# # Reordered start-up, new issue points for the down projection, and a skewed quantise for the last half unit

A Trainium2 kernel in raw Bass, reviewed for correctness before it was run.

## The reference

~~~python
import numpy as np
import jax
import jax.numpy as jnp
def _softmax(x, axis=-1):
    return jax.nn.softmax(x, axis=axis)
def _gelu(x):
    return jax.nn.gelu(x, approximate=True)
def _silu(x):
    return jax.nn.silu(x)
def _sigmoid(x):
    return jax.nn.sigmoid(x)
def _layernorm(x, axis=-1, eps=1e-05):
    m = jnp.mean(x, axis=axis, keepdims=True)
    v = jnp.var(x, axis=axis, keepdims=True)
    return (x - m) / jnp.sqrt(v + eps)
def _scatter_add(tgt, idx, src, axis=0):
    return tgt.at[idx].add(src)
def _segment_sum(src, seg, n):
    return jax.ops.segment_sum(src, seg, n)
kernel_name = 'mk_cond_seq_d1_seqx_r2_18eb6f'
def setup_inputs(seed: int=0):
    np.random.seed(seed)
    _w = jnp.asarray
    def _rec_inputs():
        import jax
        import jax.numpy as jnp
        _rk = jax.random.key(seed)
        x = -0.0003929 + 0.9999 * jax.random.normal(jax.random.fold_in(_rk, 1), (8, 512, 512), jnp.float32)
        _lenS = 512 - jax.random.randint(jax.random.fold_in(_rk, 7), (8,), 0, max(1, 512 // 4) + 1, jnp.int32)
        _lenS2 = 512 - jax.random.randint(jax.random.fold_in(_rk, 8), (8,), 0, max(1, 512 // 4) + 1, jnp.int32)
        cond_256 = -0.0209273 + 1.04763 * jax.random.normal(jax.random.fold_in(_rk, 11), (8, 128), jnp.float32)
        return (x, cond_256)
    x, cond_256 = _rec_inputs()
    def _L0_cond_setup():
        import jax, jax.numpy as jnp
        import numpy as np
        EPS = 1e-06
        def act_quant(x):
            scale = 127.0 / jnp.clip(jnp.max(jnp.abs(x), axis=-1, keepdims=True), 1e-05, None)
            return jnp.clip(jnp.round(x * scale), -128.0, 127.0) / scale
        def weight_quant(w):
            scale = 1.0 / jnp.clip(jnp.mean(jnp.abs(w)), 1e-05, None)
            return jnp.clip(jnp.round(w * scale), -1.0, 1.0) / scale
        key = jax.random.key(seed)
        k0, k1, k2, k3, k4 = jax.random.split(key, 5)
        B, S, D, FF, C = (4, 2048, 512, 2048, 128)
        return {'x': jax.random.normal(k0, (B, S, D), jnp.float32), 'cond': jax.random.normal(k1, (B, C), jnp.float32), 'norm_w': jax.random.normal(k2, (D, C), jnp.float32) * 0.02, 'up_w': jax.random.normal(k3, (2 * FF, D), jnp.float32) * 0.02, 'down_w': jax.random.normal(k4, (D, FF), jnp.float32) * 0.02}
    _L0_cond_all = _L0_cond_setup()
    _L0_cond_in = {k: v for k, v in _L0_cond_all.items() if k in ('norm_w', 'up_w', 'down_w')}
    del _L0_cond_all
    return {'x': x, 'cond_256': cond_256, 'L0_cond_norm_w': _L0_cond_in['norm_w'], 'L0_cond_up_w': _L0_cond_in['up_w'], 'L0_cond_down_w': _L0_cond_in['down_w']}
def reference(x, cond_256, L0_cond_norm_w, L0_cond_up_w, L0_cond_down_w):
    import jax
    import jax.numpy as jnp
    def _L0_cond_ref(x, cond, norm_w, up_w, down_w):
        import jax, jax.numpy as jnp
        import numpy as np
        EPS = 1e-06
        def act_quant(x):
            scale = 127.0 / jnp.clip(jnp.max(jnp.abs(x), axis=-1, keepdims=True), 1e-05, None)
            return jnp.clip(jnp.round(x * scale), -128.0, 127.0) / scale
        def weight_quant(w):
            scale = 1.0 / jnp.clip(jnp.mean(jnp.abs(w)), 1e-05, None)
            return jnp.clip(jnp.round(w * scale), -1.0, 1.0) / scale
        scale = cond @ norm_w.T + 1.0
        ms = jnp.mean(x * x, axis=-1, keepdims=True)
        h = x * (scale[:, None, :] * jax.lax.rsqrt(ms + EPS))
        u = h @ up_w.T
        val, gate = jnp.split(u, 2, axis=-1)
        h = val * jax.nn.gelu(gate, approximate=False)
        hq = h + jax.lax.stop_gradient(act_quant(h) - h)
        wq = down_w + jax.lax.stop_gradient(weight_quant(down_w) - down_w)
        y = hq @ wq.T
        return y + x
    x = _L0_cond_ref(x, cond_256, L0_cond_norm_w, L0_cond_up_w, L0_cond_down_w)
    return x
_drawn_inputs = setup_inputs
def setup_inputs(seed=0):
    import zlib
    import numpy as np
    out = dict(_drawn_inputs(seed))
    spreads = {}
    factors = {}
    for name, (base, spread) in spreads.items():
        noise = np.random.default_rng([zlib.crc32(name.encode()), seed]).standard_normal(out[name].shape)
        drawn = base * np.exp(spread * noise) if base else spread * noise
        out[name] = jnp.asarray(drawn.astype(out[name].dtype))
    for name, factor in factors.items():
        out[name] = (out[name] * factor).astype(out[name].dtype)
    return out
~~~

## The kernel before

This version passed the check below.

~~~python
import concourse.bass as bass
from concourse import mybir
from contextlib import ExitStack
def gated_ffn_program(nc, x, cond, norm_w, up_w, down_w, out):
    F32, F16, I32 = mybir.dt.float32, mybir.dt.float16, mybir.dt.int32
    ALU, ACT, AX = mybir.AluOpType, mybir.ActivationFunctionType, mybir.AxisListType
    P = nc.NUM_PARTITIONS
    B, T, D = x.shape
    C = cond.shape[1]
    FF = down_w.shape[1]
    KT = D // P
    TT = T // P
    FT = FF // P
    VG = 2
    LAST = B - 1
    MAGIC = 1.5 * 2.0 ** 23
    EXPONENT = 0x7F800000
    TINY = 2.0 ** -100
    W_GAIN = 2.0 ** 13
    H_GAIN = 2.0 ** 9
    RMS_EPS = 1e-6
    QMAX, QMIN, QEPS = 127.0, -128.0, 1e-5
    EARLY = 4
    PAIRS = FT // 2
    QUANT_FROM = 0
    PAIR_ORDER = [(EARLY // 2 + i) % PAIRS for i in range(PAIRS)]
    XPREP_AT = {4 + k: k for k in range(KT)}
    DOWN_AFTER = {8: 0, 10: 1, 12: 2, 14: 3}
    DOWN_AFTER_HALF = {8: 0, 11: 1}
    MAX_GROUPS = [(0, 4), (4, 4), (8, 4), (12, 3), (15, 1)]
    MAX_OPS = 2 * len(MAX_GROUPS) - 1
    MAX_AFTER = {s + n - 1: j for j, (s, n) in enumerate(MAX_GROUPS)}
    WSTAGE = 3
    SQUARES_0 = {0: (0, 1), 1: (2, 3)}
    RMS_0, NORMALISE_0 = 2, 3
    XPREP_AT_0 = {4 + k: k for k in range(KT)}
    DW_LOAD = {k: k for k in range(KT)}
    DW_SUM = {2 + k: k for k in range(KT)}
    DW_TOTAL = 6
    DW_SCALE = {7: 0, 9: 1, 11: 2, 12: 3}
    DW_ROUND = {8: 0, 10: 1, 12: 2, 13: 3}
    DW_T = {9: 0, 11: 1, 13: 2, 14: 3}
    x_v = x.rearrange("b (t p) d -> b p t d", p=P)
    out_v = out.rearrange("b (t p) d -> b p t d", p=P)
    up_v = up_w.rearrange("(v s p) d -> s p v d", v=VG, p=P)
    dw_v = down_w.rearrange("(k p) f -> k p f", p=P)
    ctx = ExitStack()
    with ctx:
        def sb(name, shape, dt):
            return ctx.enter_context(nc.sbuf_tensor(name, shape, dt))
        def pb(name):
            return ctx.enter_context(nc.psum_tensor(name, [P, 512], F32))
        def sem(name):
            return ctx.enter_context(nc.semaphore(name))
        wT = sb("wT", [P, FT, VG, 2 * KT * P], F16)
        dT = sb("dT", [P, FT, D], F16)
        h = sb("h", [P, (FT + EARLY) * T], F32)
        q = sb("q", [P, FT * T], F16)
        xT = sb("xT", [P, 2 * 2 * KT * T], F16)
        xin = sb("xin", [P, TT, D], F32)
        xres = sb("xres", [P, 2, D], F32)
        g = sb("g", [P, 2, T], F32)
        m = sb("m", [P, T], F32)
        mpart = sb("mpart", [P, T], F32)
        junk = sb("junk", [P, FF], F16)
        ident = sb("ident", [P, P], F32)
        ident16 = sb("ident16", [P, P], F16)
        ones = sb("ones", [P, P], F32)
        c_w = sb("c_w", [P, FT * VG], F32)
        inv_w = sb("inv_w", [P, FT * VG], F32)
        c_all = sb("c_all", [P, B * FT * VG], F32)
        c_b = sb("c_b", [P, B], F32)
        inv_b = sb("inv_b", [P, B], F32)
        scl = sb("scl", [P, KT * B], F32)
        bmax = sb("bmax", [P, B], F32)
        brow = sb("brow", [B, 1], F32)
        ss, ms, neg_half, r_pow, r_a, r_b, rstd, amax, amax_inv, qscale, dq = [
            sb(n, [P, TT], F32) for n in
            "ss ms neg_half r_pow r_a r_b rstd amax amax_inv qscale dq".split()]
        dwsum = sb("dwsum", [P, KT], F32)
        dwmean, sw, mdq = [sb(n, [P, 1], F32) for n in ("dwmean", "sw", "mdq")]
        wst = sb("wst", [P, WSTAGE, VG, D], F32)
        whl = sb("whl", [P, 2, VG, 2 * D], F16)
        ystage = whl[:, 0, :, :].rearrange("p v n -> p (v n)").bitcast(F32).rearrange("p (a d) -> p a d", a=2)
        dw2 = sb("dw2", [P, FF], F32)
        q32 = q[:, :].bitcast(F32)
        dw = [q32[:, 0:FF], q32[:, FF:2 * FF], dw2[:, :], h[:, FT * T:(FT + EARLY) * T]]
        ytail = wst[:, :, :, :].rearrange("p a v d -> p (a v) d")[:, 0:TT, :]
        tern = xres[:, :, :].rearrange("p a d -> p (a d)").bitcast(F16)
        nw = h[:, (FT - 1) * T:FT * T].rearrange("p (k c) -> p k c", k=KT)
        nwT = h[:, (FT - 2) * T:(FT - 1) * T].rearrange("p (k c) -> p k c", k=KT)
        cnd = h[0:B, (FT - 3) * T:(FT - 3) * T + C]
        cndT = h[:, (FT - 4) * T:(FT - 4) * T + B]
        class Unit:
            def __init__(self, b, i, t, n):
                self.b, self.i, self.tiles, self.cols = b, i, range(t, t + n), slice(t * P, (t + n) * P)
                self.first = isinstance(i, int) and i == 0
        def whole(b):
            return Unit(b, b, 0, TT)
        HALF_A = Unit(LAST, LAST, 0, TT // 2)
        HALF_B = Unit(LAST, LAST + 1, TT // 2, TT // 2)
        def dw_out(k, half):
            return dT[:, half * PAIRS:(half + 1) * PAIRS, k * P:(k + 1) * P], \
                X[:, :].bitcast(F16).rearrange("p (f d) -> p f d", d=P)
        def h_tiles(u, s, n):
            at = s * T + (u.b % 2 * FT * T if s < EARLY else 0)
            return h[:, bass.ds(at, n * T)].rearrange("p (n t) -> p n t", t=T)[:, :, u.cols]
        def xT_tile(b, part, k, cols=slice(0, T)):
            at = b % 2 * (2 * KT * T) + ((part * KT + k) * T + cols.start)
            return xT[:, bass.ds(at, cols.stop - cols.start)]
        def c_of(b, s, v):
            return c_all[:, bass.ds(b * (FT * VG) + (s * VG + v), 1)]
        def scl_of(b, k):
            return scl[:, bass.ds(b + k * B, 1)]
        def x_block(ap, b):
            return ap[b] if isinstance(b, int) else ap[bass.ds(b, 1)].rearrange("o p t d -> p (o t) d")
        def x_tile(ap, b, t):
            return ap[b, :, t, :] if isinstance(b, int) else ap[bass.ds(b, 1), :, t, :].rearrange("o p d -> p (o d)")
        V = [pb("V0"), pb("V1")]
        G = [pb("G0"), pb("G1")]
        X = pb("X")
        S = pb("S")
        Y = [pb("Y0"), pb("Y1")]
        WB = [S, Y[0], Y[1]]
        X0 = [X, V[1], G[1], Y[1]]
        consts_ready = sem("consts_ready")
        ident_steps = sem("ident_steps")
        cond_loaded = sem("cond_loaded")
        condT_psum = sem("condT_psum")
        condT_ready = sem("condT_ready")
        scl_psum = sem("scl_psum")
        scl_steps = sem("scl_steps")
        bmaxT_psum = sem("bmaxT_psum")
        bmax_psum = sem("bmax_psum")
        scl_ready = sem("scl_ready")
        x0_loaded = [sem(f"x0_loaded{t}") for t in range(TT)]
        x_loaded = sem("x_loaded")
        squares_ready = sem("squares_ready")
        ms_ready = sem("ms_ready")
        pow_ready = sem("pow_ready")
        newton_steps = sem("newton_steps")
        rstd_ready = sem("rstd_ready")
        xn_ready = sem("xn_ready")
        xT_psum = sem("xT_psum")
        xhi_ready = sem("xhi_ready")
        xlo_ready = sem("xlo_ready")
        w_loaded = [sem(f"w_loaded{i}") for i in range(WSTAGE)]
        w_steps = sem("w_steps")
        w_scale_ready = sem("w_scale_ready")
        whi_ready = sem("whi_ready")
        wlo_ready = sem("wlo_ready")
        wT_psum = sem("wT_psum")
        wT_ready = sem("wT_ready")
        c_ready = sem("c_ready")
        dw_loaded = [sem(f"dw_loaded{i}") for i in range(KT)]
        dw_sums = sem("dw_sums")
        dw_total_psum = sem("dw_total_psum")
        dw_steps = sem("dw_steps")
        dw_scale_ready = sem("dw_scale_ready")
        dw_scaled = sem("dw_scaled")
        dw_clipped = sem("dw_clipped")
        dw_rounded = sem("dw_rounded")
        dT_psum = sem("dT_psum")
        dT_ready = sem("dT_ready")
        gate_ready = sem("gate_ready")
        val_ready = sem("val_ready")
        gelu_done = sem("gelu_done")
        h_ready = sem("h_ready")
        max_ready = sem("max_ready")
        amaxT_psum = sem("amaxT_psum")
        amax_steps = sem("amax_steps")
        qscale_ready = sem("qscale_ready")
        dq_ready = sem("dq_ready")
        qscale_psum = sem("qscale_psum")
        q_scaled = sem("q_scaled")
        q_clipped = sem("q_clipped")
        q_ready = sem("q_ready")
        y_psum = sem("y_psum")
        y_done = sem("y_done")
        xres_loaded = [sem(f"xres_loaded{i}") for i in range(2)]
        ystage_free = [sem(f"ystage_free{i}") for i in range(2)]
        tail_stored = sem("tail_stored")
        block = ctx.enter_context(nc.Block())
        @block.sync
        def _(sp):
            def load_w(p):
                if p >= WSTAGE:
                    sp.wait_ge(wlo_ready, VG * (p - WSTAGE + 1))
                sp.dma_start(wst[:, p % WSTAGE], up_v[p]).then_inc(w_loaded[p % WSTAGE], 16)
            def load_x(b):
                sp.dma_start(xin[:, :, :], x_block(x_v, b)).then_inc(x_loaded, 16)
            def load_xres(b, t):
                sp.dma_start(xres[:, t % 2, :], x_tile(x_v, b, t)).then_inc(xres_loaded[t % 2], 16)
            def results(b):
                load_xres(b, 0)
                load_xres(b, 1)
                for t in range(TT):
                    sp.wait_ge(y_done, TT * b + (t + 1))
                    sp.dma_start(x_tile(out_v, b, t), ystage[:, t % 2, :]).then_inc(ystage_free[t % 2], 16)
                    if t + 2 < TT:
                        load_xres(b, t + 2)
            load_w(0)
            for t in range(TT):
                sp.dma_start(xin[:, t, :], x_tile(x_v, 0, t)).then_inc(x0_loaded[t], 16)
            for p in range(1, WSTAGE):
                load_w(p)
            sp.wait_ge(xT_psum, KT)
            load_x(1)
            for s in range(FT):
                if s + WSTAGE < FT:
                    load_w(s + WSTAGE)
                if s in DW_LOAD:
                    k = DW_LOAD[s]
                    sp.dma_start(dw[k], dw_v[k]).then_inc(dw_loaded[k], 16)
            sp.wait_ge(dT_psum, 2 * KT)
            with sp.Fori(1, LAST) as b:
                sp.wait_ge(xT_psum, KT * b + KT)
                load_x(b + 1)
                results(b - 1)
            sp.wait_ge(xT_psum, KT * B)
            load_x(LAST)
            results(LAST - 1)
            for t in range(TT):
                sp.wait_ge(y_done, TT * LAST + t + 1)
                sp.dma_start(out_v[LAST, :, t, :], ytail[:, t, :]).then_inc(tail_stored, 16)
            for i in range(2):
                sp.wait_ge(ystage_free[i], 16 + 16 * LAST * TT // 2)
            sp.wait_ge(tail_stored, 16 * TT)
        @block.gpsimd
        def _(pool):
            pool.memset(ident[:, :], 0.0).then_inc(ident_steps, 1)
            pool.memset(ones[:, :], 1.0)
            pool.memset(neg_half[:, :], -0.5)
            pool.wait_ge(ident_steps, 1)
            pool.affine_select(out=ident[:, :], in_=ident[:, :], compare_op=ALU.not_equal, fill=1.0,
                               base=0, pattern=[[-1, P]], channel_multiplier=1).then_inc(ident_steps, 1)
            pool.wait_ge(ident_steps, 2)
            pool.tensor_copy(ident16[:, :], ident[:, :]).then_inc(consts_ready, 1)
            def rsqrt(b):
                pool.wait_ge(ms_ready, b + 1)
                pool.tensor_tensor(r_pow[:, :], ms[:, :], neg_half[:, :], ALU.pow).then_inc(pow_ready, 1)
            rsqrt(0)
            with pool.Fori(1, B) as b:
                rsqrt(b)
        @block.scalar
        def _(act):
            act.dma_start(cnd, cond).then_inc(cond_loaded, 16)
            act.dma_start(nw, norm_w.rearrange("(k p) c -> p k c", p=P)).then_inc(cond_loaded, 16)
            act.preload_act_table(ACT.Gelu)
            def squares(b, tiles=range(TT)):
                if isinstance(b, int) and b == 0:
                    pass
                else:
                    act.wait_ge(x_loaded, 16 * b)
                for t in tiles:
                    if isinstance(b, int) and b == 0:
                        act.wait_ge(x0_loaded[t], 16)
                    sq = act.activation(junk[:, t * D:(t + 1) * D], xin[:, t, :], ACT.Square, accum_out=ss[:, t:t + 1])
                if TT - 1 in tiles:
                    sq.then_inc(squares_ready, 1)
            def normalise(b):
                act.wait_ge(rstd_ready, b + 1)
                for t in range(TT):
                    act.activation(xin[:, t, :], xin[:, t, :], ACT.Copy, scale=rstd[:, t:t + 1])\
                       .then_inc(xn_ready, 1)
            def x_high(b, k, bank=X):
                act.wait_ge(xT_psum, KT * b + (k + 1))
                act.activation(xT_tile(b, 0, k), bank[:, :], ACT.Copy, scale=scl_of(b, k)).then_inc(xhi_ready, 1)
            def w_high(p):
                act.wait_ge(w_scale_ready, p + 1)
                if p >= 2:
                    act.wait_ge(wT_psum, VG * (p - 1))
                for v in (1, 0):
                    act.activation(whl[:, p % 2, v, 0:D], wst[:, p % WSTAGE, v, :], ACT.Copy,
                                   scale=inv_w[:, VG * p + v:VG * p + v + 1]).then_inc(whi_ready, 1)
            def w_out(p, v):
                n = VG * p + (1 - v)
                act.wait_ge(wT_psum, n + 1)
                act.activation(wT[:, p, v, :], WB[n % 3][:, :].bitcast(F16), ACT.Copy).then_inc(wT_ready, 1)
            def gelu(u, s):
                act.wait_ge(gate_ready, FT * u.i + (s + 1))
                if not u.first or s >= 2:
                    act.wait_ge(h_ready, FT * u.i + (s - 1))
                act.activation(g[:, s % 2, u.cols], G[s % 2][:, u.cols], ACT.Gelu, scale=c_of(u.b, s, 1))\
                   .then_inc(gelu_done, 1)
            w_high(0)
            squares(0)
            w_out(0, 1)
            w_out(0, 0)
            w_high(1)
            act.wait_ge(scl_ready, 1)
            for k in range(KT):
                x_high(0, k, X0[k])
            for s in range(FT):
                if s + 2 < FT:
                    w_high(s + 2)
                act.wait_ge(c_ready, s + 1)
                gelu(whole(0), s)
                if s + 1 < FT:
                    w_out(s + 1, 1)
                if s in SQUARES_0:
                    squares(1, SQUARES_0[s])
                if s in DW_SUM:
                    k = DW_SUM[s]
                    act.wait_ge(dw_loaded[k], 16)
                    if k == 0:
                        act.wait_ge(squares_ready, 2)
                    else:
                        act.wait_ge(dw_sums, k)
                    act.activation(junk[:, :], dw[k], ACT.Abs, accum_out=dwsum[:, k:k + 1]).then_inc(dw_sums, 1)
                if s in DW_SCALE:
                    k = DW_SCALE[s]
                    act.wait_ge(dw_scale_ready, 1)
                    act.activation(dw[k], dw[k], ACT.Copy, scale=sw[:, 0:1]).then_inc(dw_scaled, 1)
                if s + 1 < FT:
                    w_out(s + 1, 0)
                if s in DW_T:
                    n = 2 * DW_T[s] + 2
                    act.wait_ge(dT_psum, n)
                    act.activation(*dw_out(DW_T[s], 1), ACT.Copy).then_inc(dT_ready, 1)
                if s in XPREP_AT_0:
                    x_high(1, XPREP_AT_0[s])
            act.wait_ge(c_ready, FT + 1)
            with act.Fori(1, LAST) as b:
                for s in range(FT):
                    gelu(whole(b), s)
                    if s == 0:
                        squares(b + 1)
                    if s == 3:
                        normalise(b + 1)
                    if s in XPREP_AT:
                        x_high(b + 1, XPREP_AT[s])
            for u in (HALF_A, HALF_B):
                for s in range(FT):
                    gelu(u, s)
        @block.vector
        def _(dve):
            def rms(b):
                dve.wait_ge(squares_ready, b + 1)
                dve.tensor_scalar(ms[:, :], ss[:, :], 1.0 / D, RMS_EPS, ALU.mult, ALU.add).then_inc(ms_ready, 1)
            def refine(b):
                dve.wait_ge(pow_ready, b + 1)
                dve.tensor_tensor(r_a[:, :], r_pow[:, :], r_pow[:, :], ALU.mult).then_inc(newton_steps, 1)
                dve.wait_ge(newton_steps, 3 * b + 1)
                dve.tensor_tensor(r_b[:, :], r_a[:, :], ms[:, :], ALU.mult).then_inc(newton_steps, 1)
                dve.wait_ge(newton_steps, 3 * b + 2)
                dve.tensor_scalar(r_a[:, :], r_b[:, :], -0.5, 1.5, ALU.mult, ALU.add).then_inc(newton_steps, 1)
                dve.wait_ge(newton_steps, 3 * b + 3)
                dve.tensor_tensor(rstd[:, :], r_pow[:, :], r_a[:, :], ALU.mult).then_inc(rstd_ready, 1)
            def normalise(b):
                dve.wait_ge(rstd_ready, b + 1)
                for t in range(TT):
                    dve.tensor_scalar(xin[:, t, :], xin[:, t, :], rstd[:, t:t + 1], None, ALU.mult).then_inc(xn_ready, 1)
            def x_low(b, k, bank=X):
                dve.wait_ge(xhi_ready, KT * b + (k + 1))
                dve.scalar_tensor_tensor(out=xT_tile(b, 1, k), in0=bank[:, :], scalar=scl_of(b, k),
                                         in1=xT_tile(b, 0, k), op0=ALU.mult, op1=ALU.subtract)\
                   .then_inc(xlo_ready, 1)
            def w_scale(p):
                pair = slice(VG * p, VG * p + VG)
                dve.wait_ge(w_loaded[p % WSTAGE], 16 * (p // WSTAGE + 1))
                dve.tensor_reduce(inv_w[:, pair], wst[:, p % WSTAGE, :, :], AX.X, ALU.max,
                                  apply_absolute_value=True).then_inc(w_steps, 1)
                dve.wait_ge(w_steps, 3 * p + 1)
                dve.tensor_scalar(c_w[:, pair], inv_w[:, pair], TINY, 1.0 / W_GAIN, ALU.max, ALU.mult)\
                   .then_inc(w_steps, 1)
                dve.wait_ge(w_steps, 3 * p + 2)
                dve.tensor_scalar(c_w[:, pair].bitcast(I32), c_w[:, pair].bitcast(I32), EXPONENT, None,
                                  ALU.bitwise_and).then_inc(w_steps, 1)
                dve.wait_ge(w_steps, 3 * p + 3)
                dve.reciprocal(inv_w[:, pair], c_w[:, pair]).then_inc(w_scale_ready, 1)
            def w_low(p):
                for i, v in enumerate((1, 0)):
                    dve.wait_ge(whi_ready, VG * p + i + 1)
                    dve.scalar_tensor_tensor(out=whl[:, p % 2, v, D:2 * D], in0=wst[:, p % WSTAGE, v, :],
                                             scalar=inv_w[:, VG * p + v:VG * p + v + 1],
                                             in1=whl[:, p % 2, v, 0:D], op0=ALU.mult, op1=ALU.subtract)\
                       .then_inc(wlo_ready, 1)
            def c_first(p):
                pair = slice(VG * p, VG * p + VG)
                dve.tensor_scalar(c_all[:, pair], c_w[:, pair], c_b[:, 0:1], None, ALU.mult).then_inc(c_ready, 1)
            def hidden(u, s):
                n = FT * u.i + (s + 1)
                dve.wait_ge(val_ready, n)
                dve.wait_ge(gelu_done, n)
                dve.scalar_tensor_tensor(out=h_tiles(u, s, 1).rearrange("p n t -> p (n t)"), in0=V[s % 2][:, u.cols],
                                         scalar=c_of(u.b, s, 0), in1=g[:, s % 2, u.cols],
                                         op0=ALU.mult, op1=ALU.mult).then_inc(h_ready, 1)
                if s in MAX_AFTER:
                    largest(u, MAX_AFTER[s])
            def largest(u, j):
                s, n = MAX_GROUPS[j]
                into = mpart if j > 0 else m
                dve.wait_ge(h_ready, FT * u.i + (s + n))
                if j == 0 and not u.first:
                    dve.wait_ge(amaxT_psum, u.i)
                    dve.memset(mpart[:, 0:1], 0.0)
                dve.tensor_reduce(into[:, u.cols], h_tiles(u, s, n).rearrange("p n t -> p t n"), AX.X, ALU.max,
                                  apply_absolute_value=True).then_inc(max_ready, 1)
                if j > 0:
                    dve.wait_ge(max_ready, MAX_OPS * u.i + 2 * j)
                    dve.tensor_tensor(m[:, u.cols], m[:, u.cols], mpart[:, u.cols], ALU.max).then_inc(max_ready, 1)
            def quant_scale(u):
                t = slice(u.tiles.start, u.tiles.stop)
                dve.wait_ge(amaxT_psum, u.i + 1)
                dve.tensor_reduce(qscale[:, t], X[:, u.cols].rearrange("p (t f) -> p t f", f=P), AX.X, ALU.max)\
                   .then_inc(amax_steps, 1)
                dve.wait_ge(amax_steps, 3 * u.i + 1)
                dve.tensor_scalar(amax[:, t], qscale[:, t], QEPS, None, ALU.max).then_inc(amax_steps, 1)
                dve.wait_ge(amax_steps, 3 * u.i + 2)
                dve.reciprocal(amax_inv[:, t], amax[:, t]).then_inc(amax_steps, 1)
                dve.wait_ge(amax_steps, 3 * u.i + 3)
                dve.tensor_scalar(qscale[:, t], amax_inv[:, t], QMAX, None, ALU.mult).then_inc(qscale_ready, 1)
                dve.tensor_scalar(dq[:, t], amax[:, t], mdq[:, 0:1], None, ALU.mult).then_inc(dq_ready, 1)
            def quantise(u, i):
                s = 2 * PAIR_ORDER[i]
                n = PAIRS * u.i + (i + 1)
                pair = h_tiles(u, s, 2)
                dve.wait_ge(qscale_psum, u.i + 1)
                dve.tensor_tensor(pair, pair, S[:, u.cols].unsqueeze(1).to_broadcast([P, 2, len(u.tiles) * P]),
                                  ALU.mult).then_inc(q_scaled, 1)
                dve.wait_ge(q_scaled, n)
                dve.tensor_scalar(pair, pair, QMAX, QMIN, ALU.min, ALU.max).then_inc(q_clipped, 1)
                dve.wait_ge(q_clipped, n)
                dve.tensor_scalar(q[:, s * T:(s + 2) * T].rearrange("p (n t) -> p n t", t=T)[:, :, u.cols], pair,
                                  MAGIC, MAGIC, ALU.add, ALU.subtract).then_inc(q_ready, 1)
            def y_out(u, t, bank, res, stage):
                dve.wait_ge(dq_ready, u.i + 1)
                dve.wait_ge(y_psum, TT * u.b + (t + 1))
                dve.scalar_tensor_tensor(out=stage, in0=bank[:, :], scalar=dq[:, t:t + 1], in1=res,
                                         op0=ALU.mult, op1=ALU.add).then_inc(y_done, 1)
            def behind(prev, s):
                if s < PAIRS:
                    quantise(prev, s)
                after = DOWN_AFTER if len(prev.tiles) == TT else DOWN_AFTER_HALF
                if s - 1 in after:
                    t = after[s - 1]
                    if prev is HALF_A:
                        y_out(prev, t, Y[t % 2], xin[:, t, :], ytail[:, t, :])
                    else:
                        use = 32 * prev.b + 16 * (t // 2 + 1)
                        dve.wait_ge(xres_loaded[t % 2], use)
                        dve.wait_ge(ystage_free[t % 2], use)
                        y_out(prev, t, Y[t % 2], xres[:, t % 2, :], ystage[:, t % 2, :])
            for i in range(2):
                dve.memset(dq[:, i:i + 1], 0.0).then_inc(ystage_free[i], 16)
            w_scale(0)
            dve.wait_ge(condT_psum, 1)
            dve.tensor_copy(nwT, G[0][:, :].rearrange("p (k c) -> p k c", k=KT))
            dve.tensor_copy(cndT, V[0][:, 0:B]).then_inc(condT_ready, 1)
            w_low(0)
            dve.wait_ge(scl_psum, 1)
            dve.tensor_scalar(scl[:, :], G[1][:, 0:KT * B], 1.0, None, ALU.add).then_inc(scl_steps, 1)
            dve.wait_ge(scl_steps, 1)
            dve.tensor_reduce(bmax[:, :], scl[:, :].rearrange("p (k b) -> p b k", b=B), AX.X, ALU.max,
                              apply_absolute_value=True).then_inc(scl_steps, 1)
            rms(0)
            dve.wait_ge(bmaxT_psum, 1)
            dve.tensor_reduce(brow[:, :], V[1][0:B, 0:P], AX.X, ALU.max).then_inc(scl_steps, 1)
            refine(0)
            normalise(0)
            dve.wait_ge(bmax_psum, 1)
            dve.tensor_scalar(c_b[:, :], V[0][:, 0:B], TINY, 1.0 / H_GAIN, ALU.max, ALU.mult).then_inc(scl_steps, 1)
            dve.wait_ge(scl_steps, 4)
            dve.tensor_scalar(c_b[:, :].bitcast(I32), c_b[:, :].bitcast(I32), EXPONENT, None, ALU.bitwise_and)\
               .then_inc(scl_steps, 1)
            dve.wait_ge(scl_steps, 5)
            dve.reciprocal(inv_b[:, :], c_b[:, :]).then_inc(scl_steps, 1)
            dve.wait_ge(scl_steps, 6)
            dve.tensor_tensor(scl[:, :].rearrange("p (k b) -> p k b", b=B), scl[:, :].rearrange("p (k b) -> p k b", b=B),
                              inv_b[:, :].unsqueeze(1).to_broadcast([P, KT, B]), ALU.mult).then_inc(scl_ready, 1)
            dve.wait_ge(scl_ready, 1)
            w_scale(1)
            for k in range(KT):
                x_low(0, k, X0[k])
            c_first(0)
            w_low(1)
            w_scale(2)
            def down_mean():
                dve.wait_ge(dw_total_psum, 1)
                dve.tensor_reduce(dwmean[:, :], X[:, 0:KT], AX.X, ALU.add).then_inc(dw_steps, 1)
                dve.wait_ge(dw_steps, 1)
                dve.tensor_scalar(dwmean[:, :], dwmean[:, :], 1.0 / (D * FF), QEPS, ALU.mult, ALU.max)\
                   .then_inc(dw_steps, 1)
                dve.wait_ge(dw_steps, 2)
                dve.reciprocal(sw[:, :], dwmean[:, :]).then_inc(dw_scale_ready, 1)
                dve.tensor_scalar(mdq[:, :], dwmean[:, :], 1.0 / QMAX, None, ALU.mult).then_inc(dw_steps, 1)
            def down_round(k):
                dve.wait_ge(dw_scaled, k + 1)
                dve.tensor_scalar(dw[k], dw[k], 1.0, -1.0, ALU.min, ALU.max).then_inc(dw_clipped, 1)
                dve.wait_ge(dw_clipped, k + 1)
                if k > 0:
                    dve.wait_ge(dT_psum, 2 * k)
                dve.tensor_scalar(tern, dw[k], MAGIC, MAGIC, ALU.add, ALU.subtract).then_inc(dw_rounded, 1)
            for s in range(FT):
                if s + 2 < FT:
                    w_low(s + 2)
                if s + 3 < FT:
                    w_scale(s + 3)
                if s + 1 < FT:
                    c_first(s + 1)
                if s == DW_TOTAL:
                    down_mean()
                if s in DW_T:
                    dve.wait_ge(dT_psum, 2 * DW_T[s] + 1)
                    dve.tensor_copy(*dw_out(DW_T[s], 0)).then_inc(dT_ready, 1)
                hidden(whole(0), s)
                if s == RMS_0:
                    rms(1)
                if s == NORMALISE_0:
                    refine(1)
                    normalise(1)
                if s in XPREP_AT_0:
                    x_low(1, XPREP_AT_0[s])
                if s in DW_ROUND:
                    down_round(DW_ROUND[s])
            dve.wait_ge(gelu_done, FT)
            dve.tensor_tensor(c_all[:, :].rearrange("p (b n) -> p b n", b=B),
                              c_w[:, :].unsqueeze(1).to_broadcast([P, B, FT * VG]),
                              c_b[:, :].unsqueeze(2).to_broadcast([P, B, FT * VG]), ALU.mult).then_inc(c_ready, 1)
            dve.wait_ge(c_ready, FT + 1)
            with dve.Fori(1, LAST) as b:
                quant_scale(whole(b - 1))
                for s in range(FT):
                    hidden(whole(b), s)
                    if s == 1:
                        rms(b + 1)
                    if s == 2:
                        refine(b + 1)
                    if s in XPREP_AT:
                        x_low(b + 1, XPREP_AT[s])
                    behind(whole(b - 1), s)
            for prev, u in ((whole(LAST - 1), HALF_A), (HALF_A, HALF_B)):
                quant_scale(prev)
                if prev is HALF_A:
                    dve.wait_ge(x_loaded, 16 * B)
                for s in range(FT):
                    hidden(u, s)
                    behind(prev, s)
            quant_scale(HALF_B)
            for i in range(PAIRS):
                quantise(HALF_B, i)
            for t in HALF_B.tiles:
                y_out(HALF_B, t, V[t % 2], xin[:, t, :], ytail[:, t, :])
        @block.tensor
        def _(pe):
            def transpose_x(b, k, bank=X):
                if k == 0:
                    pe.wait_ge(xn_ready, TT * b + TT)
                if bank is X and not (isinstance(b, int) and b == 0):
                    pe.wait_ge(xlo_ready, KT * b + k)
                for t in range(TT):
                    tr = pe.transpose(bank[:, t * P:(t + 1) * P], xin[:, t, k * P:(k + 1) * P], ident[:, :])
                tr.then_inc(xT_psum, 1)
            def transpose_w(p, v):
                n = VG * p + (1 - v)
                pe.wait_ge(wlo_ready, n + 1)
                if n >= 3:
                    pe.wait_ge(wT_ready, n - 2)
                bank = WB[n % 3][:, :].bitcast(F16)
                for j in range(2 * KT):
                    tr = pe.transpose(bank[:, j * P:(j + 1) * P], whl[:, p % 2, v, j * P:(j + 1) * P], ident16[:, :])
                tr.then_inc(wT_psum, 1)
            def transpose_dw(k, half):
                pe.wait_ge(dw_rounded, k + 1)
                if k == 0 and half == 0:
                    pe.wait_ge(xlo_ready, 2 * KT)
                else:
                    pe.wait_ge(dT_ready, 2 * k + half)
                for j in range(PAIRS):
                    tr = pe.transpose(X[:, :].bitcast(F16)[:, j * P:(j + 1) * P],
                                      tern[:, (half * PAIRS + j) * P:(half * PAIRS + j + 1) * P], ident16[:, :])
                tr.then_inc(dT_psum, 1)
            def up(u, s, v):
                bank, done, free = (G[s % 2], gate_ready, gelu_done) if v else (V[s % 2], val_ready, h_ready)
                if not u.first or s >= 2:
                    pe.wait_ge(free, FT * u.i + (s - 1))
                for k in range(KT):
                    if u.first and s == 0 and v:
                        pe.wait_ge(xlo_ready, k + 1)
                    high = wT[:, s, v, k * P:(k + 1) * P]
                    low = wT[:, s, v, (KT + k) * P:(KT + k + 1) * P]
                    pe.matmul(bank[:, u.cols], high, xT_tile(u.b, 0, k, u.cols), start=(k == 0), stop=False)
                    pe.matmul(bank[:, u.cols], high, xT_tile(u.b, 1, k, u.cols), start=False, stop=False)
                    mm = pe.matmul(bank[:, u.cols], low, xT_tile(u.b, 0, k, u.cols), start=False, stop=(k == KT - 1))
                mm.then_inc(done, 1)
            def transpose_max(u):
                pe.wait_ge(max_ready, MAX_OPS * u.i + MAX_OPS)
                pe.wait_ge(xlo_ready, KT * u.b + KT)
                for t in u.tiles:
                    tr = pe.transpose(X[:, t * P:(t + 1) * P], m[:, t * P:(t + 1) * P], ident[:, :])
                tr.then_inc(amaxT_psum, 1)
            def spread_scale(u):
                pe.wait_ge(qscale_ready, u.i + 1)
                for t in u.tiles:
                    tr = pe.transpose(S[:, t * P:(t + 1) * P], qscale[:, t:t + 1].to_broadcast([P, P]), ident[:, :])
                tr.then_inc(qscale_psum, 1)
            def down(u, t, bank, steps, first, last):
                for s in steps:
                    mm = pe.matmul(bank[:, :], q[:, s * T + t * P:s * T + (t + 1) * P], dT[:, s, :],
                                   start=(s == first), stop=(s == last))
                if last in steps:
                    mm.then_inc(y_psum, 1)
            def behind(prev, s):
                if s == 0:
                    spread_scale(prev)
                after = DOWN_AFTER if len(prev.tiles) == TT else DOWN_AFTER_HALF
                if s in after:
                    t = after[s]
                    pe.wait_ge(q_ready, PAIRS * prev.i + PAIRS)
                    if t >= 2:
                        pe.wait_ge(y_done, TT * prev.b + (t - 1))
                    down(prev, t, Y[t % 2], range(FT), 0, FT - 1)
            pe.wait_ge(consts_ready, 1)
            pe.wait_ge(cond_loaded, 32)
            for k in range(KT):
                pe.transpose(G[0][:, k * P:(k + 1) * P], nw[:, k, :], ident[:, :])
            pe.transpose(V[0][:, 0:B], cnd, ident[0:B, 0:B]).then_inc(condT_psum, 1)
            pe.wait_ge(condT_ready, 1)
            for k in range(KT):
                mm = pe.matmul(G[1][:, k * B:(k + 1) * B], nwT[:, k, :], cndT, start=True, stop=True)
            mm.then_inc(scl_psum, 1)
            transpose_w(0, 1)
            transpose_w(0, 0)
            pe.wait_ge(scl_steps, 2)
            pe.transpose(V[1][0:B, 0:P], bmax[:, :], ident[:, :]).then_inc(bmaxT_psum, 1)
            pe.wait_ge(scl_steps, 3)
            pe.transpose(V[0][:, 0:B], brow[:, :].to_broadcast([B, P]), ident[0:B, 0:B]).then_inc(bmax_psum, 1)
            for k in range(KT):
                transpose_x(0, k, X0[k])
            for s in range(FT):
                for v in (1, 0):
                    pe.wait_ge(wT_ready, VG * s + 2 - v)
                    up(whole(0), s, v)
                    if s + 1 < FT:
                        transpose_w(s + 1, v)
                    if s in DW_T:
                        transpose_dw(DW_T[s], 1 - v)
                    if s == DW_TOTAL and v:
                        pe.wait_ge(dw_sums, KT)
                        pe.wait_ge(xlo_ready, KT + 2)
                        pe.matmul(X[:, 0:KT], ones[:, :], dwsum[:, :], start=True, stop=True).then_inc(dw_total_psum, 1)
                if s == DW_TOTAL:
                    pe.wait_ge(dw_scale_ready, 1)
                if s in XPREP_AT_0:
                    transpose_x(1, XPREP_AT_0[s])
            pe.wait_ge(wT_ready, VG * FT)
            pe.wait_ge(dT_ready, 2 * KT)
            with pe.Fori(1, LAST) as b:
                pe.wait_ge(xlo_ready, KT * b + KT)
                for s in range(FT):
                    up(whole(b), s, 1)
                    if s == 0:
                        transpose_max(whole(b - 1))
                    up(whole(b), s, 0)
                    if s in XPREP_AT:
                        transpose_x(b + 1, XPREP_AT[s])
                    behind(whole(b - 1), s)
            pe.wait_ge(xlo_ready, KT * B)
            for prev, u in ((whole(LAST - 1), HALF_A), (HALF_A, HALF_B)):
                for s in range(FT):
                    up(u, s, 1)
                    if s == 0:
                        transpose_max(prev)
                    up(u, s, 0)
                    behind(prev, s)
            transpose_max(HALF_B)
            spread_scale(HALF_B)
            for i in range(PAIRS):
                pe.wait_ge(q_ready, PAIRS * HALF_B.i + i + 1)
                s = 2 * PAIR_ORDER[i]
                for t in HALF_B.tiles:
                    down(HALF_B, t, V[t % 2], (s, s + 1), 2 * PAIR_ORDER[0], 2 * PAIR_ORDER[-1] + 1)
_INS = ["x", "cond_256", "L0_cond_norm_w", "L0_cond_up_w", "L0_cond_down_w"]
_OUTS = [((8, 512, 512), "float32")]
def kernel(**inputs):
    import numpy as _np
    import concourse.bacc as _bacc
    from concourse import mybir as _mybir
    from concourse.bass_utils import run_bass_kernel_spmd as _run
    nc = _bacc.Bacc("TRN2", target_bir_lowering=False, num_devices=1)
    arrays, args = {}, []
    for name in _INS:
        a = _np.ascontiguousarray(inputs[name])
        arrays[f"in_{name}_dram"] = a
        args.append(nc.dram_tensor(f"in_{name}_dram", a.shape, _mybir.dt.from_np(a.dtype), kind="ExternalInput").ap())
    for i, (shape, dtype) in enumerate(_OUTS):
        dt = _mybir.dt.from_np(_np.dtype(dtype))
        args.append(nc.dram_tensor(f"out_{i}_dram", shape, dt, kind="ExternalOutput").ap())
    gated_ffn_program(nc, *args)
    r = _run(nc, [arrays], core_ids=[0])
    return r.results[0]["out_0_dram"]
~~~

## The change

The change shortens the start and the tail of the gated FFN kernel. The norm weight load moves to the sync queue with its own semaphore. The prologue on scalar, vector and tensor is reordered so that the conditioning chain and the first x tiles get through sooner. The down projection of the previous batch is issued at later steps, with separate tables for the loop and for each of the two tail halves. Quantisation is split into scale, clip and round, so that the last half unit can overlap the three across pairs instead of waiting on itself.

~~~diff
--- before.py
+++ after.py
@@ -24,10 +24,11 @@
     PAIRS = FT // 2
     QUANT_FROM = 0
     PAIR_ORDER = [(EARLY // 2 + i) % PAIRS for i in range(PAIRS)]
     XPREP_AT = {4 + k: k for k in range(KT)}
-    DOWN_AFTER = {8: 0, 10: 1, 12: 2, 14: 3}
-    DOWN_AFTER_HALF = {8: 0, 11: 1}
+    DOWN_AFTER = {9: 0, 11: 1, 13: 2, 14: 3}
+    DOWN_AFTER_IN_A = {11: 0, 12: 1, 13: 2, 14: 3}
+    DOWN_AFTER_IN_B = {9: 0, 11: 1}
     MAX_GROUPS = [(0, 4), (4, 4), (8, 4), (12, 3), (15, 1)]
     MAX_OPS = 2 * len(MAX_GROUPS) - 1
     MAX_AFTER = {s + n - 1: j for j, (s, n) in enumerate(MAX_GROUPS)}
     WSTAGE = 3
@@ -96,8 +97,12 @@
                 self.b, self.i, self.tiles, self.cols = b, i, range(t, t + n), slice(t * P, (t + n) * P)
                 self.first = isinstance(i, int) and i == 0
         def whole(b):
             return Unit(b, b, 0, TT)
+        def down_after(prev):
+            if isinstance(prev.i, int):
+                return DOWN_AFTER_IN_B if prev is HALF_A else DOWN_AFTER_IN_A
+            return DOWN_AFTER
         HALF_A = Unit(LAST, LAST, 0, TT // 2)
         HALF_B = Unit(LAST, LAST + 1, TT // 2, TT // 2)
         def dw_out(k, half):
             return dT[:, half * PAIRS:(half + 1) * PAIRS, k * P:(k + 1) * P], \
@@ -125,8 +130,9 @@
         X0 = [X, V[1], G[1], Y[1]]
         consts_ready = sem("consts_ready")
         ident_steps = sem("ident_steps")
         cond_loaded = sem("cond_loaded")
+        norm_w_loaded = sem("norm_w_loaded")
         condT_psum = sem("condT_psum")
         condT_ready = sem("condT_ready")
         scl_psum = sem("scl_psum")
         scl_steps = sem("scl_steps")
@@ -198,8 +204,9 @@
                     sp.wait_ge(y_done, TT * b + (t + 1))
                     sp.dma_start(x_tile(out_v, b, t), ystage[:, t % 2, :]).then_inc(ystage_free[t % 2], 16)
                     if t + 2 < TT:
                         load_xres(b, t + 2)
+            sp.dma_start(nw, norm_w.rearrange("(k p) c -> p k c", p=P)).then_inc(norm_w_loaded, 16)
             load_w(0)
             for t in range(TT):
                 sp.dma_start(xin[:, t, :], x_tile(x_v, 0, t)).then_inc(x0_loaded[t], 16)
             for p in range(1, WSTAGE):
@@ -244,9 +251,8 @@
                 rsqrt(b)
         @block.scalar
         def _(act):
             act.dma_start(cnd, cond).then_inc(cond_loaded, 16)
-            act.dma_start(nw, norm_w.rearrange("(k p) c -> p k c", p=P)).then_inc(cond_loaded, 16)
             act.preload_act_table(ACT.Gelu)
             def squares(b, tiles=range(TT)):
                 if isinstance(b, int) and b == 0:
                     pass
@@ -265,13 +271,13 @@
                        .then_inc(xn_ready, 1)
             def x_high(b, k, bank=X):
                 act.wait_ge(xT_psum, KT * b + (k + 1))
                 act.activation(xT_tile(b, 0, k), bank[:, :], ACT.Copy, scale=scl_of(b, k)).then_inc(xhi_ready, 1)
-            def w_high(p):
+            def w_high(p, parts=(1, 0)):
                 act.wait_ge(w_scale_ready, p + 1)
                 if p >= 2:
                     act.wait_ge(wT_psum, VG * (p - 1))
-                for v in (1, 0):
+                for v in parts:
                     act.activation(whl[:, p % 2, v, 0:D], wst[:, p % WSTAGE, v, :], ACT.Copy,
                                    scale=inv_w[:, VG * p + v:VG * p + v + 1]).then_inc(whi_ready, 1)
             def w_out(p, v):
                 n = VG * p + (1 - v)
@@ -282,16 +288,18 @@
                 if not u.first or s >= 2:
                     act.wait_ge(h_ready, FT * u.i + (s - 1))
                 act.activation(g[:, s % 2, u.cols], G[s % 2][:, u.cols], ACT.Gelu, scale=c_of(u.b, s, 1))\
                    .then_inc(gelu_done, 1)
-            w_high(0)
-            squares(0)
+            squares(0, (0,))
+            w_high(0, (1,))
+            squares(0, (1, 2, 3))
+            w_high(0, (0,))
             w_out(0, 1)
             w_out(0, 0)
-            w_high(1)
             act.wait_ge(scl_ready, 1)
             for k in range(KT):
                 x_high(0, k, X0[k])
+            w_high(1)
             for s in range(FT):
                 if s + 2 < FT:
                     w_high(s + 2)
                 act.wait_ge(c_ready, s + 1)
@@ -411,29 +419,33 @@
                 dve.reciprocal(amax_inv[:, t], amax[:, t]).then_inc(amax_steps, 1)
                 dve.wait_ge(amax_steps, 3 * u.i + 3)
                 dve.tensor_scalar(qscale[:, t], amax_inv[:, t], QMAX, None, ALU.mult).then_inc(qscale_ready, 1)
                 dve.tensor_scalar(dq[:, t], amax[:, t], mdq[:, 0:1], None, ALU.mult).then_inc(dq_ready, 1)
-            def quantise(u, i):
-                s = 2 * PAIR_ORDER[i]
-                n = PAIRS * u.i + (i + 1)
-                pair = h_tiles(u, s, 2)
+            def q_scale(u, i):
+                pair = h_tiles(u, 2 * PAIR_ORDER[i], 2)
                 dve.wait_ge(qscale_psum, u.i + 1)
                 dve.tensor_tensor(pair, pair, S[:, u.cols].unsqueeze(1).to_broadcast([P, 2, len(u.tiles) * P]),
                                   ALU.mult).then_inc(q_scaled, 1)
-                dve.wait_ge(q_scaled, n)
+            def q_clip(u, i):
+                pair = h_tiles(u, 2 * PAIR_ORDER[i], 2)
+                dve.wait_ge(q_scaled, PAIRS * u.i + (i + 1))
                 dve.tensor_scalar(pair, pair, QMAX, QMIN, ALU.min, ALU.max).then_inc(q_clipped, 1)
-                dve.wait_ge(q_clipped, n)
-                dve.tensor_scalar(q[:, s * T:(s + 2) * T].rearrange("p (n t) -> p n t", t=T)[:, :, u.cols], pair,
-                                  MAGIC, MAGIC, ALU.add, ALU.subtract).then_inc(q_ready, 1)
+            def q_round(u, i):
+                s = 2 * PAIR_ORDER[i]
+                dve.wait_ge(q_clipped, PAIRS * u.i + (i + 1))
+                dve.tensor_scalar(q[:, s * T:(s + 2) * T].rearrange("p (n t) -> p n t", t=T)[:, :, u.cols],
+                                  h_tiles(u, s, 2), MAGIC, MAGIC, ALU.add, ALU.subtract).then_inc(q_ready, 1)
             def y_out(u, t, bank, res, stage):
                 dve.wait_ge(dq_ready, u.i + 1)
                 dve.wait_ge(y_psum, TT * u.b + (t + 1))
                 dve.scalar_tensor_tensor(out=stage, in0=bank[:, :], scalar=dq[:, t:t + 1], in1=res,
                                          op0=ALU.mult, op1=ALU.add).then_inc(y_done, 1)
             def behind(prev, s):
                 if s < PAIRS:
-                    quantise(prev, s)
-                after = DOWN_AFTER if len(prev.tiles) == TT else DOWN_AFTER_HALF
+                    q_scale(prev, s)
+                    q_clip(prev, s)
+                    q_round(prev, s)
+                after = down_after(prev)
                 if s - 1 in after:
                     t = after[s - 1]
                     if prev is HALF_A:
                         y_out(prev, t, Y[t % 2], xin[:, t, :], ytail[:, t, :])
@@ -443,38 +455,40 @@
                         dve.wait_ge(ystage_free[t % 2], use)
                         y_out(prev, t, Y[t % 2], xres[:, t % 2, :], ystage[:, t % 2, :])
             for i in range(2):
                 dve.memset(dq[:, i:i + 1], 0.0).then_inc(ystage_free[i], 16)
-            w_scale(0)
             dve.wait_ge(condT_psum, 1)
             dve.tensor_copy(nwT, G[0][:, :].rearrange("p (k c) -> p k c", k=KT))
             dve.tensor_copy(cndT, V[0][:, 0:B]).then_inc(condT_ready, 1)
-            w_low(0)
+            w_scale(0)
             dve.wait_ge(scl_psum, 1)
             dve.tensor_scalar(scl[:, :], G[1][:, 0:KT * B], 1.0, None, ALU.add).then_inc(scl_steps, 1)
             dve.wait_ge(scl_steps, 1)
             dve.tensor_reduce(bmax[:, :], scl[:, :].rearrange("p (k b) -> p b k", b=B), AX.X, ALU.max,
                               apply_absolute_value=True).then_inc(scl_steps, 1)
-            rms(0)
             dve.wait_ge(bmaxT_psum, 1)
             dve.tensor_reduce(brow[:, :], V[1][0:B, 0:P], AX.X, ALU.max).then_inc(scl_steps, 1)
-            refine(0)
-            normalise(0)
             dve.wait_ge(bmax_psum, 1)
             dve.tensor_scalar(c_b[:, :], V[0][:, 0:B], TINY, 1.0 / H_GAIN, ALU.max, ALU.mult).then_inc(scl_steps, 1)
             dve.wait_ge(scl_steps, 4)
             dve.tensor_scalar(c_b[:, :].bitcast(I32), c_b[:, :].bitcast(I32), EXPONENT, None, ALU.bitwise_and)\
                .then_inc(scl_steps, 1)
+            rms(0)
             dve.wait_ge(scl_steps, 5)
             dve.reciprocal(inv_b[:, :], c_b[:, :]).then_inc(scl_steps, 1)
             dve.wait_ge(scl_steps, 6)
             dve.tensor_tensor(scl[:, :].rearrange("p (k b) -> p k b", b=B), scl[:, :].rearrange("p (k b) -> p k b", b=B),
                               inv_b[:, :].unsqueeze(1).to_broadcast([P, KT, B]), ALU.mult).then_inc(scl_ready, 1)
+            w_low(0)
+            refine(0)
+            normalise(0)
             dve.wait_ge(scl_ready, 1)
+            c_first(0)
+            x_low(0, 0, X0[0])
+            x_low(0, 1, X0[1])
             w_scale(1)
-            for k in range(KT):
-                x_low(0, k, X0[k])
-            c_first(0)
+            x_low(0, 2, X0[2])
+            x_low(0, 3, X0[3])
             w_low(1)
             w_scale(2)
             def down_mean():
                 dve.wait_ge(dw_total_psum, 1)
@@ -537,10 +551,15 @@
                 for s in range(FT):
                     hidden(u, s)
                     behind(prev, s)
             quant_scale(HALF_B)
-            for i in range(PAIRS):
-                quantise(HALF_B, i)
+            for i in range(PAIRS + 2):
+                if i < PAIRS:
+                    q_scale(HALF_B, i)
+                if 1 <= i <= PAIRS:
+                    q_clip(HALF_B, i - 1)
+                if i >= 2:
+                    q_round(HALF_B, i - 2)
             for t in HALF_B.tiles:
                 y_out(HALF_B, t, V[t % 2], xin[:, t, :], ytail[:, t, :])
         @block.tensor
         def _(pe):
@@ -603,30 +622,31 @@
                     mm.then_inc(y_psum, 1)
             def behind(prev, s):
                 if s == 0:
                     spread_scale(prev)
-                after = DOWN_AFTER if len(prev.tiles) == TT else DOWN_AFTER_HALF
+                after = down_after(prev)
                 if s in after:
                     t = after[s]
                     pe.wait_ge(q_ready, PAIRS * prev.i + PAIRS)
                     if t >= 2:
                         pe.wait_ge(y_done, TT * prev.b + (t - 1))
                     down(prev, t, Y[t % 2], range(FT), 0, FT - 1)
             pe.wait_ge(consts_ready, 1)
-            pe.wait_ge(cond_loaded, 32)
+            pe.wait_ge(norm_w_loaded, 16)
             for k in range(KT):
                 pe.transpose(G[0][:, k * P:(k + 1) * P], nw[:, k, :], ident[:, :])
+            pe.wait_ge(cond_loaded, 16)
             pe.transpose(V[0][:, 0:B], cnd, ident[0:B, 0:B]).then_inc(condT_psum, 1)
             pe.wait_ge(condT_ready, 1)
             for k in range(KT):
                 mm = pe.matmul(G[1][:, k * B:(k + 1) * B], nwT[:, k, :], cndT, start=True, stop=True)
             mm.then_inc(scl_psum, 1)
-            transpose_w(0, 1)
-            transpose_w(0, 0)
             pe.wait_ge(scl_steps, 2)
             pe.transpose(V[1][0:B, 0:P], bmax[:, :], ident[:, :]).then_inc(bmaxT_psum, 1)
             pe.wait_ge(scl_steps, 3)
             pe.transpose(V[0][:, 0:B], brow[:, :].to_broadcast([B, P]), ident[0:B, 0:B]).then_inc(bmax_psum, 1)
+            transpose_w(0, 1)
+            transpose_w(0, 0)
             for k in range(KT):
                 transpose_x(0, k, X0[k])
             for s in range(FT):
                 for v in (1, 0):
~~~

## The check

The check is the build for the chip, then a run in the instruction-level simulator with its race detector on. The run must end, and the outputs must be finite and agree with the reference within bounds. The ways it can end:

A. it passes
B. a data race: two accesses to the same memory (SBUF, PSUM or DRAM) that nothing orders, a PSUM bank conflict among them
C. a semaphore race: a wait that different increments can meet, or an increment or clear that is not ordered with a wait and can change what the wait sees
D. deadlock or hang: instructions wait on each other for ever, whether the build finds the cycle, the simulator stops, or the run times out
E. NaN or inf turns up in an output or on the way
F. wrong values: finite, but they differ from the reference by more than the check allows
G. a read of memory that was never written or still holds another tile's data, or an access out of bounds
H. the build refuses the kernel: no space, an operand or instruction that the hardware rules do not allow, or a check of the builder such as low-precision accumulation
I. the chip stops the program with an error

## The review, before the run

**Prologue, deadlock hunt.**
- PE waits `norm_w_loaded` 16 (one DMA), then `cond_loaded` 16 (now one DMA), and raises `condT_psum`.
- DVE copies, raises `condT_ready`, and runs `w_scale(0)`. Its waits on `scl_psum`, `bmaxT_psum` and `bmax_psum` meet PE's new order, which does both bmax transposes before `transpose_w(0, ...)`.
- ACT's first `w_high(0, (1,))` needs only `w_scale_ready` 1, which DVE raises before any wait on ACT. `squares(0, (1, 2, 3))` then raises `squares_ready`, which DVE's `rms(0)` awaits.
- `w_low(0)` needs `whi_ready` 1 and 2. Both `w_high(0)` parts precede ACT's first `wT_psum` wait, in v order (1, 0) as `w_low` counts them.
- `normalise(0)` raises `xn_ready` to 4. PE has by then passed `transpose_w`, since `wlo_ready` is 2.
- `x_high` k needs `xT_psum` k+1 and `scl_ready`. `w_high(1)` needs `w_scale_ready` 2, raised between `x_low(0, 1)` and `x_low(0, 2)`, and neither x_low waits on `w_high(1)`. There is no cycle.

**Same-engine hazards after the moves.**
- `c_first(0)` reads `c_w` (`w_steps` 3 awaited) and `c_b` (`scl_steps` 5 awaited).
- `x_low` reads `scl` after `wait_ge(scl_ready, 1)`.
- `w_low(0)` reads `inv_w`, ordered through ACT's wait on `w_scale_ready`.
- `refine(0)` reads `ms`, ordered through Pool's `pow_ready`.
- `normalise(0)` overwrites `xin` after `squares_ready`. That increment sits on ACT's last square, so the earlier tile-0 square is covered too.
- Pool's `neg_half` memset precedes the `consts_ready` increment, which reaches `ms_ready` through PE and DVE.

**PSUM banks in the prologue.**
- V1: brow is read before `scl_steps` 3, and PE waits for 3 and later for `xn_ready`.
- V0: the `c_b` read precedes `xn_ready`, which precedes `up`.
- G1: scl is read before `scl_steps` 1. It is read again by `x_low(0, 2)`, and the first `up` waits `xlo_ready` up to 4.
- Y1: `transpose_w(1, 1)` follows that same `up`, so `X0[3]` has been read.
- S and Y0 take weight transposes 0 and 1 only; transpose 3 waits `wT_ready` 1.

**Down tables.**
- Loop: PE issues at 9, 11, 13, 14 and DVE evacuates at 10, 12, 14, 15. PE at 13 needs `y_out(0)` (DVE 10); PE at 14 needs `y_out(1)` (DVE 12).
- First tail half: PE 11–14, DVE 12–15. PE at 13 needs DVE 12, whose `hidden(12)` uses `up` from PE step 12. PE at 14 needs DVE 13, and `up(13)` is already issued.
- Second half: PE 9, 11 and DVE 10, 12.
- The largest key is 14, so `s - 1 in after` reaches every tile.
- In `Fori`, `prev.i` is a register expression, so `down_after` gives the loop table. `whole(LAST - 1)` is an int unit and gets the first-half table on both engines.
- Y reuse by t = 0 and 1 is ordered by `q_ready`, which DVE raises after the previous unit's `y_out`.
- `use` counts for `xres_loaded` and `ystage_free` still match: 16 initial plus 32 per batch.

**Skewed quantise.**
- HALF_B has i = 8, so the base is 64. `q_clip(i-1)` waits `q_scaled` 64+i, raised by `q_scale(i-1)`. `q_round(i-2)` waits `q_clipped` 64+i-1.
- Ten trips run each stage for pairs 0–7 once. `q_ready` reaches 72, PE's last wait.
- Only columns 256–511 are written, and HALF_A's down reads columns 0–255.
- S stays untouched until the end.

**Other.**
- `nw` aliases h tile 15, written by `hidden` only at s = 15, long after `condT_psum`.
- One added semaphore brings the total to about 68 of the 256 on the core, of which some are reserved.
- The arithmetic is unchanged, so numerics are as before.

The least trusted place is the reordered prologue across ACT, DVE and PE; every wait in it traces to an earlier increment.

A 93%, B 2%, C 1%, D 2%, E 0.3%, F 0.7%, G 0.4%, H 0.5%, I 0.1%

Forecast: A

## The result

The version passed the check.

## Why

The run passed, and the code accounts for it in each area the change touches.

**Prologue order.** Two of DVE's moves each needed a matching move on another engine. DVE now runs `w_low(0)` after the whole conditioning chain, so `wlo_ready` stays at 0 until `bmax_psum` has been met. PE therefore has to do both bmax transposes before `transpose_w(0, 1)`, and it does. Had `transpose_w(0, 1)` stayed in its old place, PE would have stood at its wait for `wlo_ready` 1, ahead of the transpose that raises `bmaxT_psum`. DVE would have stood at `dve.wait_ge(bmaxT_psum, 1)`, ahead of `w_low(0)`, and neither could move.

The second pair is ACT and DVE. DVE now runs `w_scale(1)` between `x_low(0, 1)` and `x_low(0, 2)`, and ACT runs `w_high(1)` after all four `x_high`. With `w_high(1)` in its old place, ACT would have waited for `w_scale_ready` 2 before the first `x_high`. DVE, at `x_low(0, 0)`, would have waited for `xhi_ready` 1 before `w_scale(1)`. Neither variant was run.

**Split load.** `cond_loaded` and `norm_w_loaded` each receive one DMA, and PE waits 16 on each. The old wait of 32 on `cond_loaded` would never have been met.

**Squares.** `squares(0, (0,))` raises nothing, because `if TT - 1 in tiles` is false. The second call raises `squares_ready` once, so `rms(0)` still sees one increment for the block.

**PSUM banks at the start.**
- `X0[3]` is Y1, which `transpose_w(1, 1)` also writes. The latter follows the first `up`, whose `pe.wait_ge(xlo_ready, k + 1)` reaches 4, so both readers of Y1 are done.
- For the writes of `up`, G1 and V1 are covered by the same wait, and V0 by `xn_ready`. The conditioning chain's reads of G1 and V1 are done before `transpose_x` by PE's waits for `scl_steps` 2 and 3.
- The two transposes moved later use S and Y0, which hold nothing else then.

**Down tables.** PE and DVE both take the table from `down_after(prev)`, so they cannot disagree on the step. In the first tail half PE computes tile 1 at step 12 and tile 3 at step 14, both in Y1. Tile 3 waits for two `y_done` of that batch, and DVE raises the second at step 13. What that step needs from PE is `up` of step 13 and tile 1 of step 12, both already issued. A key of 15 would have lost the tile, because DVE tests `s - 1 in after` and its last s is 15.

**Skewed quantise.** HALF_B has index 8, so 64 increments precede it on each of `q_scaled` and `q_clipped`. `q_clip(HALF_B, i - 1)` waits for 64 + i, which is the increment of `q_scale(HALF_B, i - 1)`. The three conditions run each stage eight times over ten trips, and `q_ready` ends at 72, the last value PE waits for. With a range of `PAIRS + 1`, `q_ready` would have ended at 71 and PE would have waited for ever (not run).

The operations and their operands are as in the version that passed before, so the numbers are expected to stay the same.

The evidence is one passing run of the whole version. It does not show which guards were needed at the timings the simulator used, nor whether the reordering saves any time.

## On a chip

The pass rests on the simulator and its race detector. The Trainium skill's PSUM page says that two engines on one bank and quadrant at once raise an error on silicon and spoil data, so a chip run would test the bank ordering at real latencies; the code guards each bank with semaphores. Nothing shown ran on a chip.

## The review in hindsight

The forecast was right. The deciding step was the prologue trace: it set PE's new order, "which does both bmax transposes before `transpose_w(0, ...)`", against DVE's waits on `scl_psum`, `bmaxT_psum` and `bmax_psum`, and it placed `w_scale_ready` 2 "between `x_low(0, 1)` and `x_low(0, 2)`" against ACT's later `w_high(1)`. Those are the two places where DVE's move without the other engine's would have closed a cycle.

The counts for the skewed loop and the check that the largest key is 14 closed the tail in the same way.

One line is loose. It says that the counts for `xres_loaded` and `ystage_free` match with "16 initial plus 32 per batch". Only `ystage_free` has the initial 16, from the two memsets on `dq`. `xres_loaded` starts at 0 and meets the same `use` value because its wait counts the load of the current tile, while `ystage_free` counts the stores before it. The conclusion stands for both.

## What to carry to other kernels

When a prologue is reordered across engines, list each engine's waits and increments in the new order, and for every moved producer check that no engine meets a wait on it before the step that lets the producer run. When a load moves to another queue, recount the waits on the old semaphore; the Trainium skill's DMA page advises one semaphore per transfer in flight, since completions of one can fill the count of another. When a loop is skewed, count each stage's trips and the final semaphore value, and check that a table shared by two engines has no key that the later engine's offset pushes past its last step.
